# A change to a kernel

A Trainium2 kernel in Tile for eight cores. Each change is traced through the code before it is run; then its result is given, and at the end why.

## The inputs

From the reference program:

~~~python
kernel_name = 'mk_decoder_preln_d1_seqx_r4_526f86'
~~~

The reference program's inputs, by name, type and shape, before any split over the cores:

~~~text
x: bfloat16 [4, 512, 512]
ctx_2048: bfloat16 [4, 512, 512]
L0_attn_Wq: bfloat16 [512, 512]
L0_attn_Wk: bfloat16 [128, 512]
L0_attn_Wv: bfloat16 [128, 512]
L0_attn_Wo: bfloat16 [512, 512]
L0_ffn_w_gate: bfloat16 [2048, 512]
L0_ffn_w_up: bfloat16 [2048, 512]
L0_ffn_w_down: bfloat16 [512, 2048]
~~~

## The kernel

This version passes the check below.

~~~python
import numpy as np
from concourse import bass, mybir
from concourse.masks import make_identity
BF = mybir.dt.bfloat16
F32 = mybir.dt.float32
F16 = mybir.dt.float16
ACT = mybir.ActivationFunctionType
ALU = mybir.AluOpType
AX = mybir.AxisListType
MANUAL = {mybir.EngineType.SP}
GROUPS = [list(range(8))]
NEG = -1e30
MAGIC = 1536.0
EPS = 1e-5
def input_shard_spec():
    c8 = ("core_a", "core_b", "hbm")
    return {
        "x": (("core_a", "core_b"), None, None),
        "ctx_2048": (("core_a", "core_b"), None, None),
        "L0_ffn_w_gate": (c8, None),
        "L0_ffn_w_up": (c8, None),
        "L0_ffn_w_down": (None, c8),
    }
def kernel(tc, ins, outs):
    nc = tc.nc
    out = outs[0]
    V, S, G, T_ = nc.vector, nc.scalar, nc.gpsimd, nc.tensor
    from contextlib import ExitStack
    with ExitStack() as es:
        cp = es.enter_context(tc.sbuf_pool(name="const", bufs=1))
        wk = es.enter_context(tc.sbuf_pool(name="work", bufs=2))
        w1 = es.enter_context(tc.sbuf_pool(name="work1", bufs=1))
        pp = es.enter_context(tc.sbuf_pool(name="probs", bufs=5))
        ps_x = es.enter_context(tc.psum_pool(name="ps_x", bufs=3))
        ps_s = es.enter_context(tc.psum_pool(name="ps_s", bufs=2))
        ps_o = es.enter_context(tc.psum_pool(name="ps_o", bufs=1))
        xn = cp.tile([128, 4, 512], BF, name="xn")
        for t in range(4):
            (nc.sync if t % 2 == 0 else nc.scalar).dma_start(
                out=xn[:, t], in_=ins["x"][0, t * 128:(t + 1) * 128, :])
        wnat = {}
        for n, q in (("L0_attn_Wk", nc.scalar), ("L0_attn_Wq", nc.sync), ("L0_attn_Wv", nc.scalar)):
            o = ins[n].shape[0]
            wnat[n] = cp.tile([128, o // 128, 512], BF, name=n)
            q.dma_start(out=wnat[n][:], in_=ins[n][:, :].rearrange("(t p) i -> p t i", p=128))
        fw = cp.tile([128, 3, 1024], BF, name="fw")
        nc.scalar.dma_start(out=fw[:, 0].rearrange("p (t i) -> p t i", t=2),
                            in_=ins["L0_ffn_w_gate"][:, :].rearrange("(t p) i -> p t i", p=128))
        nc.sync.dma_start(out=fw[:, 1].rearrange("p (t i) -> p t i", t=2),
                          in_=ins["L0_ffn_w_up"][:, :].rearrange("(t p) i -> p t i", p=128))
        nc.scalar.dma_start(out=fw[:, 2].rearrange("p (t i) -> p t i", t=4),
                            in_=ins["L0_ffn_w_down"][:, :].rearrange("(t p) i -> p t i", p=128))
        wo = cp.tile([128, 4, 512], BF, name="wo")
        nc.sync.dma_start(out=wo[:], in_=ins["L0_attn_Wo"][:, :].rearrange("(t p) i -> p t i", p=128))
        pid = nc.partition_id()
        par = pid % 2
        xo = cp.tile([128, 2, 512], BF, name="xo")
        co = cp.tile([128, 2, 512], BF, name="co")
        for dst, src in ((xo, ins["x"]), (co, ins["ctx_2048"])):
            v = src[0, :, :].rearrange("(t s w p) f -> s w p t f", t=2, s=2, w=2)
            for s in range(2):
                nc.sync.dma_start(out=dst[64 * s:64 * s + 64, :, :], in_=v[s, bass.ds(par, 1)])
        coz = cp.tile([128, 2, 2, 512], BF, name="coz")
        vc = ins["ctx_2048"][0, :, :].rearrange("(t s w p) f -> s w p t f", t=2, s=2, w=2)
        for s in range(2):
            nc.sync.dma_start(out=coz[64 * s:64 * s + 64, :, s, :], in_=vc[s, bass.ds(par, 1)])
        ident = cp.tile([128, 128], BF, name="ident")
        make_identity(nc, ident[:])
        nhalf = cp.tile([128, 1], F32, name="nhalf")
        G.memset(nhalf[:], -0.5)
        warm = cp.tile([128, 1], F32, name="warm")
        S.activation(warm[:], nhalf[:], ACT.Exp)
        wkT = cp.tile([128, 4, 8, 32], BF, name="wkT")
        V.memset(wkT[:].rearrange("p k g d -> p (k g) d").bitcast(F32)[:, :, 8:16], 0.0)
        wqT = cp.tile([128, 4, 4, 8, 32], BF, name="wqT")
        V.memset(wqT[:].rearrange("p k j g d -> p (k j g) d").bitcast(F32)[:, :, 8:16], 0.0)
        def layernorm_stats(src, n, tag):
            st = wk.tile([128, n, 6], F32, name="st" + tag)
            mv = wk.tile([128, n, 2], F32, name="mv" + tag)
            rs = wk.tile([128, n], F32, name="rs" + tag)
            for t in range(n):
                V.bn_stats(st[:, t], src(t))
                V.bn_aggr(mv[:, t], st[:, t])
            V.tensor_scalar(rs[:], mv[:, :, 1], EPS, None, ALU.add)
            G.tensor_tensor(rs[:], rs[:], nhalf[:], ALU.pow)
            return mv, rs
        xl = xn
        xlT = cp.tile([128, 4, 512], BF, name="xlT")
        ident16 = cp.tile([128, 128], F16, name="ident16")
        V.tensor_copy(ident16[:], ident[:])
        ones = cp.tile([128, 128], F32, name="ones")
        V.memset(ones[:], 1.0)
        ones_b = cp.tile([128, 128], BF, name="ones_b")
        V.memset(ones_b[:], 1.0)
        qT = [cp.tile([128, 4, 4, 64], BF, name="qT%d" % s) for s in range(2)]
        kT = [cp.tile([128, 4, 512], BF, name="kT%d" % s) for s in range(2)]
        own = xlT[:].rearrange("p k (t w q) -> p k t w q", t=4, w=2)
        def qk(s):
            pm = ps_x.tile([128, 512], F32, name="x")
            for k in range(4):
                T_.matmul(pm[:], wkT[:, k, 4 * s:4 * s + 4, :], xlT[:, k, :], start=(k == 0), stop=False)
            T_.matmul(pm[:], e16[:].rearrange("p c d -> p (c d)"), onerow[:], start=False, stop=True)
            for c in range(4):
                if c % 2:
                    V.tensor_scalar(kT[s][:, c], pm[:], cm[:, c:c + 1], None, ALU.mult)
                else:
                    S.activation(kT[s][:, c], pm[:], ACT.Copy, scale=cm[:, c:c + 1])
            yield
            pm = ps_s.tile([128, 4, 4, 64], F32, name="s")
            for jj in range(4):
                for k in range(4):
                    T_.matmul(pm[:, jj], wqT[:, k, jj, 4 * s:4 * s + 4, :], own[:, k, :, bass.ds(par, 1), :],
                              start=(k == 0), stop=(k == 3))
                if jj % 2:
                    (V.tensor_copy if jj == 1 else S.copy)(
                        qT[s][:, :, jj - 1:jj + 1, :].rearrange("p t j q -> p j t q"), pm[:, jj - 1:jj + 1])
                yield
        woT = cp.tile([128, 4, 512], BF, name="woT")
        def v_and_rest():
            pm = ps_x.tile([128, 4, 128], F32, name="x")
            for t in range(4):
                for k in range(4):
                    T_.matmul(pm[:, t], xlT[:, k, t * 128:(t + 1) * 128], wvT[:, k], start=(k == 0), stop=(k == 3))
            S.copy(vp[:, :, :, 0:16], pm[:].rearrange("p t (g d) -> p t g d", d=16))
            yield
            for T in range(2):
                pt = ps_s.tile([128, 4, 128], BF, name="s")
                for nb in range(4):
                    T_.transpose(pt[:, nb], co[:, T, nb * 128:(nb + 1) * 128], ident[:])
                S.copy(vT[:, T, :, :, 0:64], pt[:].rearrange("p n (h c) -> p n h c", h=2))
                yield
            for k in range(4):
                pt = ps_s.tile([128, 4, 128], BF, name="s")
                for ob in range(4):
                    T_.transpose(pt[:, ob], wo[:, ob, k * 128:(k + 1) * 128], ident[:])
                S.copy(woT[:, k].rearrange("p (b o) -> p b o", b=4), pt[:])
                yield
        def max_pass(T, s, res):
            for t2 in range(2):
                t = 2 * T + t2
                W = (t + 1) * 128
                npk = 2 if t < 2 else 1
                for jp0 in range(0, 2, npk):
                    for c in range(4):
                        st = ps_x.tile([128, npk, W], F32, name="x")
                        for i in range(npk):
                            T_.matmul(st[:, i], qT[s][:, t, 2 * (jp0 + i):2 * (jp0 + i) + 2, :],
                                      kT[s][:, c, 0:W], start=True, stop=(T == 1))
                            if T == 0:
                                T_.matmul(st[:, i, W - 128:W], sel[:, 0:2, :], mk, start=False, stop=True)
                        if T == 0:
                            V.tensor_reduce(mxh[T][:, s, t2, jp0:jp0 + npk, c, 16], st[:], axis=AX.X,
                                            op=ALU.max, negate=True)
                        else:
                            jk = wk.tile([128, 512], BF, name="jk")
                            V.tensor_tensor_reduce(jk[:, 0:W], st[:, 0], mq[:, 512 - W:512], -1.0, 3e38,
                                                   ALU.add, ALU.min, mxh[T][:, s, t2, jp0, c, 16:17])
                        yield
            q2 = wk.tile([128, 2, 4, 64], BF, name="q2_%d" % s)
            pt = ps_x.tile([128, 4, 128], BF, name="x")
            for t2 in range(2):
                for jp in range(2):
                    T_.transpose(pt[:, t2 * 2 + jp], mxh[T][:, s, t2, jp].rearrange("p c d -> p (c d)"), ident[:])
            V.tensor_tensor(q2[:].rearrange("p t j q -> p (t j q)"), pt[:].rearrange("p a b -> p (a b)"),
                            qT[s][:, 2 * T:2 * T + 2].rearrange("p t j q -> p (t j q)"), ALU.add)
            res[s] = q2
            yield
        def exp_pass(T, s, res, on):
            q2 = res[s]
            ot = ps_o.tile([128, 4, 4, 17], F32, name="o")
            state = {"first": True}
            last = 2 * T + 1
            def pv(k, cs, pr):
                for i, c in enumerate(cs):
                    g = 4 * s + c
                    for j in range(4):
                        if k < last:
                            T_.matmul(ot[:, c, j, :], pr[:, i, j * 128:j * 128 + 128], vp[:, k, g, :],
                                      start=state["first"], stop=False, skip_group_check=True)
                        else:
                            T_.matmul(ot[64:128, c, j, :], pr[:, i, j * 64:j * 64 + 64], vp[:, k, g, :],
                                      start=False, stop=True, skip_group_check=True)
                        state["first"] = False
            pend = []
            for k in range(2 * T + 2):
                for c0 in range(0, 4, 2):
                    cs = (c0, c0 + 1)
                    ks = slice(k * 128, (k + 1) * 128)
                    st = ps_s.tile([128, 2, 512], F32, name="s")
                    pr = pp.tile([128, 2, 512], BF, name="p")
                    if k < last:
                        sv = st[:].rearrange("p i (j t q) -> p i j t q", j=4, t=2)
                        for i, c in enumerate(cs):
                            T_.matmul(sv[:, i], kT[s][:, c, ks], q2[:].rearrange("p t j q -> p j t q"),
                                      start=True, stop=(k < last - 1))
                        for i in range(2 if k == last - 1 else 0):
                            T_.matmul(sv[:, i, :, 0, :], mk, sel[:], start=False, stop=True)
                        S.activation(pr[:], st[:], ACT.Exp, scale=0.25)
                    else:
                        for i, c in enumerate(cs):
                            T_.matmul(st[:, i, 0:256], kT[s][:, c, ks], q2[:, 1], start=True, stop=False)
                        for i in range(2):
                            T_.matmul(st[:, i, 0:256], mk, sel[:], start=False, stop=True)
                        S.activation(pr[:, :, 0:256], st[:, :, 0:256], ACT.Exp, scale=0.25)
                    pend.append((k, cs, pr))
                    yield
                    if len(pend) > 1:
                        pv(*pend.pop(0))
                        yield
            while pend:
                pv(*pend.pop(0))
                yield
            ov = ot[:].rearrange("p c j d -> p (c j) d")
            rr = wk.tile([128, 16], F32, name="rr")
            V.reciprocal(rr[:], ov[:, :, 16])
            V.tensor_tensor(on[:, s * 256:(s + 1) * 256].rearrange("p (a d) -> p a d", d=16), ov[:, :, 0:16],
                            rr[:].unsqueeze(2).to_broadcast([128, 16, 16]), ALU.mult)
            yield
        x3 = cp.tile([128, 2, 512], F32, name="x3")
        def cross(T, on):
            pt = ps_x.tile([128, 4, 128], BF, name="x")
            for k in range(4):
                T_.transpose(pt[:, k], on[:, k * 128:(k + 1) * 128], ident[:])
            oT = wk.tile([128, 4, 128], BF, name="oT")
            S.copy(oT[:], pt[:])
            yield
            pm = ps_x.tile([128, 512], F32, name="x")
            for k in range(4):
                T_.matmul(pm[:], oT[:, k], woT[:, k], start=(k == 0), stop=(k == 3))
            x2 = wk.tile([128, 512], F32, name="x2")
            V.tensor_tensor(x2[:], pm[:], xo[:, T], ALU.add)
            mv, rs = layernorm_stats(lambda _: x2[:], 1, "b")
            qx = wk.tile([128, 512], BF, name="qx")
            V.tensor_scalar(qx[:], x2[:], mv[:, 0, 0:1], rs[:, 0:1], ALU.subtract, ALU.mult)
            yield
            nm = wk.tile([128, 2, 4], F32, name="nm")
            dg = w1.tile([128, 2, 4, 128], BF, name="dg")
            for mb in range(4):
                sts = [ps_x.tile([128, 512], F32, name="x") for _ in range(2)]
                for hh in range(2):
                    T_.matmul(sts[hh][:], qx[:, mb * 128:(mb + 1) * 128], coz[:, T, hh, :], start=True, stop=True)
                for hh in range(2):
                    V.tensor_reduce(nm[:, hh, mb:mb + 1], sts[hh][:], axis=AX.X, op=ALU.max, negate=True)
                    V.tensor_scalar(dg[:, hh, mb], ident[:], nm[:, hh, mb:mb + 1], None, ALU.mult)
                yield
            rn = wk.tile([128, 4, 2, 64], BF, name="rn")
            def normalise(hh, ot):
                rx = wk.tile([128, 4], F32, name="rx")
                V.reciprocal(rx[:], ot[:, :, 64])
                V.tensor_tensor(rn[:, :, hh], ot[:, :, 0:64], rx[:].unsqueeze(2).to_broadcast([128, 4, 64]), ALU.mult)
            def pv(ot, hh, nb, pr):
                for mb in range(4):
                    T_.matmul(ot[:, mb], pr[:, mb * 128:mb * 128 + 128], vT[:, T, nb, hh],
                              start=(nb == 0 and mb == 0), stop=(nb == 3), skip_group_check=True)
            if T == 0:
                ots = [ps_x.tile([128, 4, 65], F32, name="x") for _ in range(2)]
                prev = None
                for nb in range(5):
                    if nb < 4:
                        pr = pp.tile([128, 2, 512], BF, name="p")
                        st = ps_s.tile([128, 2, 512], F32, name="s")
                        for hh in range(2):
                            T_.matmul(st[:, hh], coz[:, T, hh, nb * 128:(nb + 1) * 128], qx[:], start=True, stop=False)
                        for hh in range(2):
                            T_.matmul(st[:, hh], ones_b[:], dg[:, hh], start=False, stop=True)
                        S.activation(pr[:], st[:], ACT.Exp, scale=0.125)
                        yield
                    if nb > 0:
                        for hh in range(2):
                            pv(ots[hh], hh, nb - 1, prev[:, hh])
                        yield
                    prev = pr
                for hh in range(2):
                    normalise(hh, ots[hh])
                yield
            else:
                pend = []
                for hh in range(2):
                    ot = ps_o.tile([128, 4, 65], F32, name="o")
                    for nb in range(4):
                        st = ps_x.tile([128, 512], F32, name="x")
                        T_.matmul(st[:], coz[:, T, hh, nb * 128:(nb + 1) * 128], qx[:], start=True, stop=False)
                        T_.matmul(st[:], ones_b[:], dg[:, hh], start=False, stop=True)
                        pr = pp.tile([128, 2, 512], BF, name="p")
                        S.activation(pr[:, 0], st[:], ACT.Exp, scale=0.125)
                        pend.append((ot, hh, nb, pr[:, 0]))
                        if len(pend) > 2:
                            pv(*pend.pop(0))
                        yield
                    while pend:
                        pv(*pend.pop(0))
                    normalise(hh, ot)
                yield
            pt = ps_x.tile([128, 4, 128], BF, name="x")
            for mb in range(4):
                T_.transpose(pt[:, mb], rn[:, mb].rearrange("p h c -> p (h c)"), ident[:])
            V.tensor_tensor(x3[:, T], x2[:], pt[:].rearrange("p a b -> p (a b)"), ALU.add)
            yield
        wq_all = cp.tile([128, 3, 8, 1024], BF, name="wq_all")
        fwT = cp.tile([128, 3, 1024], BF, name="fwT")
        asum = cp.tile([128, 4], F32, name="asum")
        G.memset(asum[:], 0.0)
        tot_all = cp.tile([128, 8, 4], F32, name="tot_all")
        wsc = cp.tile([128, 4], F32, name="wsc")
        mgc = cp.tile([128, 1], F32, name="mgc")
        G.memset(mgc[:], MAGIC)
        junk = w1.tile([128, 1024], BF, name="junk")
        def w_abs(m):
            S.activation(junk[:], fw[:, m], ACT.Abs, accum_out=asum[:, m:m + 1])
        def w_sum():
            pm = ps_x.tile([128, 4], F32, name="x")
            T_.matmul(pm[:], ones[:], asum[:], start=True, stop=True)
            tot = cp.tile([128, 4], F32, name="tot")
            V.tensor_copy(tot[:], pm[:])
            with tc.collective(replica_groups=GROUPS, shared_outs=[tot_all[:]], sems=1, stream="tot") as cc:
                (recv,) = cc.sems
                inc = cc.remote_dma_broadcast_einops(tot_all[:], tot[:], remote_sem=recv, repeat="R p f -> S p R f")
                cc.wait_inc(recv, inc, acquire=[tot_all[:]])
            yield
        rws = cp.tile([128, 4], F32, name="rws")
        def w_ternary():
            V.tensor_reduce(wsc[:], tot_all[:].rearrange("p r f -> p f r"), axis=AX.X, op=ALU.add)
            V.tensor_scalar(wsc[:], wsc[:], 1.0 / 1048576.0, EPS, ALU.mult, ALU.add)
            V.reciprocal(rws[:], wsc[:])
            yield
            for m in range(3):
                pt = ps_s.tile([128, 8, 128], BF, name="s")
                for i in range(8):
                    c0 = (i % 2) * 512 + i // 2 * 128 if m < 2 else (i % 4) * 256 + i // 4 * 128
                    T_.transpose(pt[:, i], fw[:, m, c0:c0 + 128], ident[:])
                t16 = w1.tile([128, 1024], F16, name="t16")
                S.activation(t16[:], pt[:].rearrange("p a b -> p (a b)"), ACT.Identity, scale=rws[:, m:m + 1],
                             bias=mgc[:])
                t1 = w1.tile([128, 1024], BF, name="t1")
                V.tensor_scalar(t1[:], t16[:], -MAGIC, 1.0, ALU.add, ALU.min)
                V.tensor_scalar(fwT[:, m], t1[:], -1.0, None, ALU.max)
                with tc.collective(replica_groups=GROUPS, shared_outs=[wq_all[:, m]], sems=1, stream="w%d" % m) as cc:
                    (recv,) = cc.sems
                    inc = cc.remote_dma_broadcast_einops(wq_all[:, m], fwT[:, m], remote_sem=recv,
                                                         repeat="R p f -> S p R f")
                    cc.wait_inc(recv, inc, acquire=[wq_all[:, m]])
                yield
        def ffn(T):
            mv, rs = layernorm_stats(lambda _: x3[:, T], 1, "c")
            xc = w1.tile([128, 512], F32, name="xc")
            V.tensor_scalar(xc[:], x3[:, T], mv[:, 0, 0:1], None, ALU.subtract)
            sc = wk.tile([128, 8], F32, name="sc")
            V.tensor_reduce(sc[:, 0:1], xc[:], axis=AX.X, op=ALU.max, apply_absolute_value=True)
            V.tensor_scalar(sc[:, 1:2], sc[:, 0:1], rs[:], 1.0 / 127.0, ALU.mult, ALU.mult)
            V.tensor_scalar(sc[:, 1:2], sc[:, 1:2], EPS, None, ALU.add)
            V.reciprocal(sc[:, 2:3], sc[:, 1:2])
            V.tensor_tensor(sc[:, 2:3], sc[:, 2:3], rs[:], ALU.mult)
            xq = wk.tile([128, 512], F16, name="xq")
            V.tensor_scalar(xq[:], xc[:], sc[:, 2:3], MAGIC, ALU.mult, ALU.add)
            V.tensor_scalar(sc[:, 3:4], sc[:, 1:2], wsc[:, 0:1], 0.5, ALU.mult, ALU.mult)
            V.scalar_tensor_tensor(sc[:, 4:5], sc[:, 1:2], wsc[:, 1:2], sc[:, 3:4], ALU.mult, ALU.mult)
            yield
            pt = ps_x.tile([128, 4, 128], F16, name="x")
            for k in range(4):
                T_.transpose(pt[:, k], xq[:, k * 128:(k + 1) * 128], ident16[:])
            xqT = wk.tile([128, 4, 128], BF, name="xqT")
            V.tensor_scalar(xqT[:], pt[:], -MAGIC, 127.0, ALU.add, ALU.min)
            yield
            h = wk.tile([128, 4, 512], BF, name="h")
            am = wk.tile([128, 4], F32, name="am")
            for oc in range(4):
                gu = []
                st2 = ps_s.tile([128, 2, 512], F32, name="s")
                for m in range(2):
                    st = st2[:, m]
                    w = wq_all[:, m].rearrange("p r (k o) -> p k r o", k=4)
                    for k in range(4):
                        T_.matmul(st, xqT[:, k], w[:, k, 2 * oc:2 * oc + 2, :], start=(k == 0), stop=(k == 3))
                    gu.append(st)
                th = w1.tile([128, 512], F32, name="th")
                S.activation(th[:], gu[0], ACT.Tanh, scale=sc[:, 3:4])
                a = wk.tile([128, 512], F32, name="a")
                V.scalar_tensor_tensor(a[:], th[:], 1.0, gu[0], ALU.add, ALU.mult)
                V.scalar_tensor_tensor(h[:, oc], a[:], sc[:, 4:5], gu[1], ALU.mult, ALU.mult)
                V.tensor_reduce(am[:, oc:oc + 1], h[:, oc], axis=AX.X, op=ALU.max, apply_absolute_value=True)
                yield
            V.tensor_reduce(sc[:, 5:6], am[:], axis=AX.X, op=ALU.max)
            V.tensor_scalar(sc[:, 6:7], sc[:, 5:6], 1.0 / 127.0, EPS, ALU.mult, ALU.add)
            V.reciprocal(sc[:, 7:8], sc[:, 6:7])
            dsc = wk.tile([128, 1], F32, name="dsc")
            V.tensor_scalar(dsc[:], sc[:, 6:7], wsc[:, 2:3], None, ALU.mult)
            hqT = wk.tile([128, 16, 128], BF, name="hqT")
            pms = [ps_o.tile([128, 256], F32, name="o"), ps_x.tile([128, 256], F32, name="x")]
            def down(hf, oc):
                for i in range(oc * 4, oc * 4 + 4):
                    w0 = (i % 2) * 512 + hf * 256
                    T_.matmul(pms[hf][:], hqT[:, i], wq_all[:, 2, i // 2, w0:w0 + 256], start=(i == 0), stop=(i == 15))
            for oc in range(5):
                if oc < 4:
                    hq = wk.tile([128, 512], F16, name="hq")
                    V.tensor_scalar(hq[:], h[:, oc], sc[:, 7:8], MAGIC, ALU.mult, ALU.add)
                    pt = ps_x.tile([128, 4, 128], F16, name="x")
                    for k in range(4):
                        T_.transpose(pt[:, k], hq[:, k * 128:(k + 1) * 128], ident16[:])
                    V.tensor_scalar(hqT[:, oc * 4:oc * 4 + 4], pt[:], -MAGIC, 127.0, ALU.add, ALU.min)
                if oc > 0:
                    down(0, oc - 1)
                yield
            y = wk.tile([128, 512], BF, name="y")
            ov = out[:, :, :].rearrange("b (t s w p) f -> t s p b w f", t=2, s=2, w=2)
            for hf in range(2):
                f = slice(hf * 256, hf * 256 + 256)
                for oc in range(4 if hf else 0):
                    down(1, oc)
                V.scalar_tensor_tensor(y[:, f], pms[hf][:], dsc[:], x3[:, T, f], ALU.mult, ALU.add)
                if T == 0:
                    ya = w1.tile([128, 8, 256], BF, name="ya%d" % hf)[:]
                else:
                    ya = (wo[:] if hf else fw[:, 0:2]).rearrange("p m (a f) -> p (m a) f", f=256)
                with tc.collective(replica_groups=GROUPS, shared_outs=[ya], sems=1, stream="y%d%d" % (T, hf)) as cc:
                    (recv,) = cc.sems
                    inc = cc.remote_dma_broadcast_einops(ya, y[:, f], remote_sem=recv, repeat="R p f -> S p R f")
                    cc.wait_inc(recv, inc, acquire=[ya])
                yv = ya.rearrange("p (b w) f -> p b w f", w=2)
                for s in range(2):
                    for w in range(2):
                        (nc.sync if s == 0 else nc.scalar).dma_start(out=ov[T, s][:, :, w, f],
                                                                     in_=yv[64 * s:64 * s + 64, :, w, :])
            yield
        def run(*streams):
            while True:
                for i, (g, n) in enumerate(streams):
                    for _ in range(n):
                        try:
                            next(g)
                        except StopIteration:
                            if i == 0:
                                return
                            break
        def step(g, n):
            for _ in range(n):
                next(g)
        def seq(*gens):
            for g in gens:
                yield from g
        on = [wk.tile([128, 512], BF, name="on") for _ in range(2)]
        q2a, q2b = {}, {}
        with tc.manual_schedule(engines={mybir.EngineType.PE, mybir.EngineType.Activation}):
            pt = ps_x.tile([128, 4, 128], BF, name="x")
            for k in range(4):
                T_.transpose(pt[:, k], wnat["L0_attn_Wk"][:, 0, k * 128:(k + 1) * 128], ident[:])
            S.copy(wkT[:, :, :, 0:16], pt[:].rearrange("p k (g d) -> p k g d", d=16))
            for t in range(4):
                mv, rs = layernorm_stats(lambda _: xn[:, t], 1, "a%d" % t)
                V.tensor_scalar(xl[:, t], xn[:, t], mv[:, 0, 0:1], rs[:], ALU.subtract, ALU.mult)
                pt = ps_s.tile([128, 4, 128], BF, name="s")
                for k in range(4):
                    T_.transpose(pt[:, k], xl[:, t, k * 128:(k + 1) * 128], ident[:])
                V.tensor_copy(xlT[:, :, t * 128:(t + 1) * 128], pt[:])
            cm = cp.tile([128, 4], F32, name="cm")
            G.memset(cm[:], 0.0)
            for c in range(4):
                G.memset(cm[32 * c:32 * c + 32, c:c + 1], 1.0)
            e16 = cp.tile([1, 4, 32], BF, name="e16")
            onerow = cp.tile([1, 512], BF, name="onerow")
            G.memset(e16[:], 0.0)
            G.memset(e16[:, :, 16:17], 1.0)
            G.memset(onerow[:], 1.0)
            mxh = [cp.tile([128, 2, 2, 2, 4, 32], BF, name="mxh%d" % T) for T in range(2)]
            for T in range(2):
                G.memset(mxh[T][:].rearrange("p a b c d e -> p (a b c d e)").bitcast(F32), 0.0)
            bq = cp.tile([128, 192], BF, name="bq")
            mq = cp.tile([128, 512], BF, name="mq")
            G.memset(bq[:].bitcast(F32), 0.0)
            for i in range(2):
                v = bq[64 * i:64 * i + 64]
                G.affine_select(out=v, in_=v, compare_op=ALU.is_ge, fill=NEG, base=64,
                                pattern=[[-1, 192]], channel_multiplier=1)
            G.memset(mq[:].bitcast(F32), 0.0)
            G.tensor_copy(mq[:, 384:512], bq[:, bass.ds(64 - par * 64, 128)])
            mk = mq[:, 384:512]
            sel = cp.tile([128, 4, 64], BF, name="sel")
            G.tensor_copy(sel[:], ident[:, 0:64].unsqueeze(1).to_broadcast([128, 4, 64]))
            vp = cp.tile([128, 4, 8, 17], BF, name="vp")
            G.memset(vp[:, :, :, 16:17], 1.0)
            vT = cp.tile([128, 2, 4, 2, 65], BF, name="vT")
            G.memset(vT[:, :, :, :, 64:65], 1.0)
            for hh in range(2):
                for T in range(2):
                    G.memset(coz[64 - 64 * hh:128 - 64 * hh, T, hh].bitcast(F32), 0.0)
            for k in range(4):
                pt = ps_x.tile([128, 4, 128], BF, name="x")
                for ob in range(4):
                    T_.transpose(pt[:, ob], wnat["L0_attn_Wq"][:, ob, k * 128:(k + 1) * 128], ident[:])
                S.copy(wqT[:, k, :, :, 0:16].rearrange("p j g d -> p g j d"),
                              pt[:].rearrange("p b (g j d) -> p (b g) j d", g=2, j=4))
            w_abs(0)
            q0 = qk(0)
            next(q0)
            w_abs(1)
            for _ in q0:
                pass
            w_abs(2)
            wvT = cp.tile([128, 4, 128], BF, name="wvT")
            pt = ps_x.tile([128, 4, 128], BF, name="x")
            for k in range(4):
                T_.transpose(pt[:, k], wnat["L0_attn_Wv"][:, 0, k * 128:(k + 1) * 128], ident[:])
            S.copy(wvT[:], pt[:])
        with tc.manual_schedule(engines=MANUAL):
            m00, m01, m10, m11 = [max_pass(T, s, q) for T, q in ((0, q2a), (1, q2b)) for s in range(2)]
            x0, x1 = cross(0, on[0]), cross(1, on[1])
            f0, f1 = ffn(0), ffn(1)
            pro = seq(qk(1), v_and_rest())
            run((m00, 2), (pro, 1), (w_sum(), 1))
            for _ in range(2):
                next(pro)
            wt = w_ternary()
            e00 = exp_pass(0, 0, q2a, on[0])
            run((e00, 1), (m01, 1), (pro, 1))
            run((m01, 1), (pro, 1))
            e01 = exp_pass(0, 1, q2a, on[0])
            run((e01, 1), (m10, 1), (pro, 1))
            run((pro, 1))
            run((m10, 1), (wt, 0))
            step(x0, 2)
            e10 = exp_pass(1, 0, q2b, on[1])
            e11 = exp_pass(1, 1, q2b, on[1])
            run((m11, 1), (e10, 1), (wt, 1))
            run((e10, 1))
            run((wt, 1))
            step(x0, 4)
            run((e11, 1))
            step(x1, 2)
            run((x0, 1))
            step(x1, 4)
            step(f0, 2)
            run((x1, 1))
            step(f1, 2)
            step(f0, 4)
            step(f1, 4)
            run((f0, 1))
            run((f1, 1))
~~~

## The check

Each version is built for the chip and then run in the instruction-level simulator with its race detector on. The run must end, and the outputs must be finite and agree with the reference within bounds. A version can fail by a data race, a semaphore race, a deadlock, NaN or inf, wrong values, a read of memory that it has not written, or a refusal by the build. The simulator fills memory that was never written with NaN and refuses most reads of bytes that still belong to an earlier tile. Tile gives a tile its slot at its first write; tiles of one tag take their slots in the order in which the code first writes them, while other ready work may be reordered; a deadlock over slots is found when the kernel is built. The race detector takes semaphore waits and drains, with what follows from them, as order. Queue order serves between TensorE's matmuls and transposes, except in the row-tile case below; on another engine it does not order a compute instruction's write after an earlier compute instruction's read, whatever the distance. It also counts as data races, when nothing orders them, two engines on one PSUM bank and 32-partition quadrant, reads included; two matmuls from different row tiles of one tiling mode into one bank and quadrant; and two Pool instructions in which different Q7 cores both read or both write the same 16 partitions, the cores being counted from each operand's start partition. A wait on an engine's compute instruction covers its earlier compute instructions. Most reads of SBUF or PSUM bytes last written under another tensor's name are refused, padding included.

## Change 1, to the kernel above

~~~diff
--- before.py
+++ after.py
@@ -516,7 +516,7 @@
             e01 = exp_pass(0, 1, q2a, on[0])
             run((e01, 1), (m10, 1), (pro, 1))
             run((pro, 1))
-            run((m10, 1), (wt, 0))
+            run((m10, 1), (wt, 1))
             step(x0, 2)
             e10 = exp_pass(1, 0, q2b, on[1])
             e11 = exp_pass(1, 1, q2b, on[1])
@@ -524,11 +524,11 @@
             run((e10, 1))
             run((wt, 1))
             step(x0, 4)
-            run((e11, 1))
+            run((e11, 3), (x0, 1))
             step(x1, 2)
-            run((x0, 1))
+            step(f0, 1)
             step(x1, 4)
-            step(f0, 2)
+            step(f0, 1)
             run((x1, 1))
             step(f1, 2)
             step(f0, 4)
~~~

### Trace

1. The hunks, in order.
   - Hunk 1: `run((m10, 1), (wt, 0))` becomes `(wt, 1)`. The ternary stream now starts during `m10`; this touches `tot_all`, `wsc`, `rws`, tag "s" of `ps_s`, `fwT`, `wq_all` and the streams w0 to w2.
   - Hunk 2a: `run((e11, 1))` becomes `run((e11, 3), (x0, 1))`. This interleaves `cross(0)` with `exp_pass(1, 1)` and touches tags "s", "o", "p" and "x".
   - Hunk 2b: `run((x0, 1))` between the two `x1` steps is removed and `step(f0, 1)` stands there.
   - Hunk 2c: `step(f0, 2)` becomes `step(f0, 1)`, so `f0` still gets two steps before `run((x1, 1))`.

2. Hunk 1: does `wt` start with its inputs produced? `w_sum()` is the third stream of `run((m00, 2), (pro, 1), (w_sum(), 1))`. Its one body, with the collective that fills `tot_all`, is emitted in the first round. `w_ternary` then reads `tot_all` into `wsc` and `rws` and transposes `fw`, all loaded long before. The first read follows its writer.

3. How far does `wt` get? `m10` yields 2·2·4 = 16 times, plus 1 after the `q2` add, so 17. `e01` (T=0) has 4 blocks: 4 + 3 + 1 + 1 = 9 yields, so `run((e01, 1), (m10, 1), (pro, 1))` advances `m10` by 9. Eight remain, and `wt` has 4 yields, so it ends inside this run. Later, `run((m11, 1), (e10, 1), (wt, 1))` meets StopIteration at i=2 and takes `break`; `run((wt, 1))` returns at once. No weight block is lost.

4. Do the slots of tag "s" suffer in hunk 1? Each `pt` of `w_ternary` is written by transposes and read by one `S.activation` before its yield, and `max_pass` uses tag "x". Two slots in turn serve that, and nothing is held across a yield.

5. Hunk 2a: how many steps does `x0` receive? For T=1, `exp_pass` runs k=0..3 and c0 = 0, 2, which is 8 blocks. Each block yields after its exp, giving 8. `if len(pend) > 1` is false in block 1 and true in blocks 2 to 8, giving 7. `while pend` has one entry left, giving 1. The end gives 1. The total is 17 yields.

6. `run` takes three `next` calls per round for `e11`. Rounds 1 to 5 use 15, each followed by one `x0` step. In round 6 yields 16 and 17 succeed; the third call raises StopIteration with `i == 0`, and `return` is taken before `x0` is reached. `x0` gets exactly 5 steps.

7. How many does `cross(0)` need? After `oT`: 1. After `qx`: 2. The `mb` loop: 3 to 6. nb=0: 7. nb=1: 8 and 9. nb=2: 10 and 11. nb=3: 12 and 13. nb=4: 14. After `normalise`: 15. After the `x3` add: 16. `step(x0, 2)` and `step(x0, 4)` reach 6, and the five steps reach 11. The generator stops after the `pv` for nb−1 = 1.

8. Is `x0` resumed anywhere below? The remaining calls are `step(x1, 2)`, `step(f0, 1)`, `step(x1, 4)`, `step(f0, 1)`, `run((x1, 1))`, then steps and runs of `f0` and `f1`. The only line that drained it, `run((x0, 1))`, is the removed one. So nb=2 and nb=3, `normalise` and `V.tensor_tensor(x3[:, T], x2[:], ...)` for T=0 are never emitted.

9. Does another line write `x3[:, 0]`? `x3` is written only by that line in `cross`; `x1` writes `x3[:, 1]`. `f0` begins with `layernorm_stats(lambda _: x3[:, T], 1, "c")`, hence `V.bn_stats(st[:, t], src(t))` on `x3[:, 0]`, followed by the `xc` subtraction on the same bytes. Nothing in the emitted program writes them, so no wait can order a producer before them. The final `y` add for T=0 also reads `x3[:, 0, f]`.

10. Does an earlier fault pre-empt this in hunk 2a? The `ots` pair takes two of three "x" slots, and `e11` uses "s", "o" and "p". Each score tile is consumed by the exp emitted right after it, and at most two "p" tiles of `e11` plus `prev` and the new `pr` of `x0` are pending, 4 of 5. The abandoned `ots` have matmuls as last accesses, so later "x" tiles are not blocked by a missing reader. No slot cycle appears.

11. Weighing: hunk 1 closes. The lost tail of `x0` is certain on every schedule, and `f0`'s first instruction meets it. The memory holds NaN from the fill, but the unwritten read comes before any NaN arithmetic or output. At that point `x3` also has no earlier write in code order, so a builder refusal is a smaller possibility. The forecast is failure by a read of `x3[:, 0]`, which was never written.

Verdict before the run: it reads memory that it has not written, or goes out of bounds (chance of passing: 2 in 100).

### Result

The version read memory that it had not written, or went out of bounds.

~~~text
concourse.bass_interp.WorkerFailure: Worker process crashed during simulation: 1 (exit code 1), 3 (exit code 1), 4 (exit code 1), 5 (exit code 1), 6 (exit code 1), 7 (exit code 1), 8 (exit code 1)
Worker 1 raised RuntimeError: Attempt to read data for sbuf tensor x3_173 (id: 29) accessed memory that's uninitialized
(The other workers' errors are in this exception's `raised`, and on stderr.)
~~~

## Trying a fix

Steps 6 to 9 found it: the "uninitialized" tensor `x3_173` is `x3`, whose half 0 is unwritten because `x0` stops after 11 of 16 yields. A repair must drain `x0` before `step(f0, 1)`; doing so before `step(x1, 2)` also frees both `ots` slots first.

~~~diff
--- before.py
+++ after.py
@@ -526,4 +526,5 @@
             step(x0, 4)
             run((e11, 3), (x0, 1))
+            run((x0, 1))
             step(x1, 2)
             step(f0, 1)
~~~

The added run emits the last five yields of `x0`, the `x3` add included, before `f0` reads that half. `dg` has one buffer, and its last use by `x0` now precedes the writes by `x1`. The `ots` pair is normalised before `x1` asks for "x" slots. The early weight stream and early first step of `f0` might still hide a second fault behind the crash, but slots and operands were followed through both, so passing is likely. Chance of passing: 91 in 100.

The patched version passed the check.

The run confirms that the added `run((x0, 1))` closes the read and that the rest of change 1 passes with it; the patched version was not run on a chip. The patch cures the fault. In the kernel before change 1, `step(x1, 2)` stood ahead of the last ten `x0` yields; with the patch it follows all of them. The same run between `step(x1, 2)` and the first `step(f0, 1)` would, by the code, also emit the writer before its reader. No hunk was tested alone.

## Why change 1 failed

The deciding rule is in the code: a generator emits only what it is stepped through, and `run` returns when its first stream ends. The half `x3[:, 0]` has one writer, the last work of `cross(0)`. In the passing kernel `run((x0, 1))`, placed before `step(f0, 2)`, emitted that writer.

A chip would be harmed (not run): by the code, layernorm and the final add for T=0 would use whatever those SBUF bytes held, giving wrong output rows.

The trace in hindsight. The forecast was right, by the true cause. Steps 5 to 9 decided it, but step 8 is false where it says that nb=2 and nb=3 are never emitted: yield 10 follows the scores and `S.activation` of pass nb=2, and yield 11 follows its `pv` for block 1. What is missing is the `pv` of blocks 2 and 3, the scores and `S.activation` of pass nb=3, `normalise`, the transposes of `rn` and the `x3` add.

The counts for `m10` (17) and `e01` (9) recount correctly. The first result settles step 11's doubt: the build did not refuse, and the simulator stopped at the read. The patched version passed with hunk 1 in place, which agrees with steps 2 to 4.

To carry over. When an edit interleaves or moves generator streams, add up every step each generator receives against its yields, noting that `run` returns when its first stream ends, and check that each write is emitted before the step that reads it.
